# A change to a kernel

A Trainium2 kernel in raw Bass. Each change is traced through the code before it is run; then its result is given, and at the end why.

## The inputs

From the reference program:

~~~python
kernel_name = 'mk_adaln_ffn_d2_seqx_r4_9c569e'
~~~

The reference program's inputs, by name, type and shape:

~~~text
x: float32 [8, 256, 256]
itok_B_0_8: int32 [8]
itok_B_0_6: int32 [8]
L0_cond_W1: float32 [10, 256, 64]
L0_cond_b1: float32 [10, 64]
L0_cond_W2: float32 [10, 64, 256]
L0_cond_b2: float32 [10, 256]
L0_cond_gamma: float32 [10, 256]
L0_cond_beta: float32 [10, 256]
L0_ffn_w1: float32 [1024, 256]
L0_ffn_conv_w: float32 [1024, 1, 3]
L0_ffn_conv_b: float32 [1024]
L0_ffn_w2: float32 [256, 1024]
L1_cond_down_w: float32 [8, 256, 128]
L1_cond_down_b: float32 [8, 128]
L1_cond_up_w: float32 [8, 128, 256]
L1_cond_up_b: float32 [8, 256]
L1_cond_ln_g: float32 [8, 256]
L1_cond_ln_b: float32 [8, 256]
L1_ffn_router_weight: float32 [16, 256]
L1_ffn_router_bias: float32 [16]
L1_ffn_w_gate: float32 [16, 128, 256]
L1_ffn_w_up: float32 [16, 128, 256]
L1_ffn_w_down: float32 [16, 256, 128]
~~~

## The kernel

This version passes the check below. Parts that the changes do not touch are left out, as marked.

~~~python
from contextlib import ExitStack
import concourse.bass as bass
from concourse import mybir
ALU = mybir.AluOpType
ACT = mybir.ActivationFunctionType
AX_X = mybir.AxisListType.X
F32 = mybir.dt.float32
BF16 = mybir.dt.bfloat16
I32 = mybir.dt.int32
U32 = mybir.dt.uint32
P = 128
MAGIC = 1.5 * 2.0 ** 23
LN_EPS = 1e-5
QUANT_MIN = 1e-5
QMAX = 127.0
GROUPS, GROUPS_KEPT, TOP_K = 4, 2, 4
NEG_INF = -1e9
ROUTED_SCALE = 2.5
def build(nc, x, xT, id0, id1, l0_w1, l0_b1, l0_w2b2, l0_gamma, l0_beta, w1T, conv, w2T,
          l1_down, l1_down_b, l1_up, l1_up_b, l1_gamma, l1_beta, routerT, router_bias,
          gate_upT, downT, out, sent, done):
    NB, S, D = x.shape
    TOK = NB * S
    NT = TOK // P
    TB = S // P
    DK = D // P
    A0 = l0_w1.shape[2]
    A1 = l1_down.shape[2]
    F = w1T.shape[1]
    FC = F // P
    NP = FC // 2
    E = routerT.shape[1]
    HI = downT.shape[0]
    ROW = sent.shape[1]
    REGION = TOK + P
    ROUTE = [(0, 2), (2, 4), (4, 6), (6, 7), (7, 8)]
    GT = max(TB * (hi - lo) for lo, hi in ROUTE)
    PE_PAIRS = (3,)
    RT = 8
    assert A1 == P and HI == P and TB == 2 and DK == 2 and ROUTE[-1][1] == NB
    LIVE = (TOP_K * TOK + E * (P - 1)) // P
    RING = 8
    DIGITS = 5
    WORDS = (RING + 2) // DIGITS
    TILES = (LIVE + RING - 1) // RING * RING
    with ExitStack() as ctx:
        def sb(name, shape, dt=F32):
            return ctx.enter_context(nc.sbuf_tensor(name, shape, dt))
        def ps(name, cols):
            return ctx.enter_context(nc.psum_tensor(name, [P, cols], F32))
        def sem(name):
            return ctx.enter_context(nc.semaphore(name))
        p_pair = [ps(f"p_pair{n}", 512) for n in range(2)]
        p_tok = ps("p_tok", 2048)
        p_a = ps("p_a", 512)
        p_c = ps("p_c", 512)
        ident = sb("ident", [P, P])
        ones = sb("ones", [P, P])
        ones_b = sb("ones_b", [P, P], BF16)
        before = sb("before", [P, P], BF16)
        ternary1 = sb("ternary1", [P, DK, F], BF16)
        ternary2 = sb("ternary2", [P, FC, D], BF16)
        convs = sb("convs", [P, FC, 4])
        diag = sb("diag", [P, len(PE_PAIRS), 2, 3, P])
        wstat = sb("wstat", [P, 2])
        wmean = sb("wmean", [P, 2])
        wscale = sb("wscale", [P, 2])
        gate_up = sb("gate_up", [P, E, DK, 2 * HI])
        down = sb("down", [P, E, D])
        router = sb("router", [P, DK, E])
        rbias = sb("rbias", [P, E])
        xs = sb("xs", [P, NT, D])
        xTb = [sb(f"xTb{n}", [P, DK, S]) for n in range(2)]
        w1b = [sb(f"w1b{n}", [P, DK, A0]) for n in range(2)]
        w2b = [sb(f"w2b{n}", [A0 + 1, D]) for n in range(2)]
        b1b = [sb(f"b1b{n}", [A0, 1]) for n in range(2)]
        ga0 = [sb(f"ga0_{n}", [P, D]) for n in range(2)]
        be0 = [sb(f"be0_{n}", [P, D]) for n in range(2)]
        hT = sb("hT", [A0 + 1, S])
        ya = sb("ya", [P, TB, D])
        bn_a = sb("bn_a", [P, TB, 6])
        mv_a = sb("mv_a", [P, TB, 2])
        rstd_a = sb("rstd_a", [P, TB])
        q1 = sb("q1", [P, 4, TB])
        za = sb("za", [P, TB, D])
        qT = [sb(f"qT{n}", [P, DK, S], BF16) for n in range(2)]
        deq_bc = [sb(f"deq_bc{n}", [P, S]) for n in range(2)]
        gb = [sb(f"gb{n}", [P, 2, S + 2]) for n in range(2)]
        cb = [sb(f"cb{n}", [P, 2, S]) for n in range(2)]
        sbuf_s = [sb(f"act{n}", [P, FC, S]) for n in range(2)]
        q2 = sb("q2", [P, 4, TB])
        zb = sb("zb", [P, TB, F])
        q2T = sb("q2T", [P, FC, S], BF16)
        wdn = [sb(f"wdn{n}", [P, DK, A1]) for n in range(2)]
        wup = [sb(f"wup{n}", [P, D]) for n in range(2)]
        bdn = [sb(f"bdn{n}", [P, 1]) for n in range(2)]
        bup = [sb(f"bup{n}", [P, D]) for n in range(2)]
        ga1 = [sb(f"ga1_{n}", [P, D]) for n in range(2)]
        be1 = [sb(f"be1_{n}", [P, D]) for n in range(2)]
        x1b = sb("x1b", [P, TB, D])
        x1T = sb("x1T", [P, DK, S])
        zk = sb("zk", [P, S])
        yk = sb("yk", [P, TB, D])
        bn_c = sb("bn_c", [P, TB, 6])
        mv_c = sb("mv_c", [P, TB, 2])
        rstd_c = sb("rstd_c", [P, TB])
        xf = sb("xf", [P, TB, D])
        xfT = sb("xfT", [P, DK, S])
        half = sb("half", [P, NT])
        lg = sb("lg", [P, NT, E])
        score = sb("score", [P, GT, E])
        choice = sb("choice", [P, GT, E])
        g_hi = sb("g_hi", [P, GT * GROUPS, 2])
        g_two = sb("g_two", [P, GT * GROUPS, 2])
        g_t = sb("g_t", [P, 2, GT * GROUPS])
        g_sum = sb("g_sum", [P, GT, GROUPS])
        g_gt = sb("g_gt", [P, GT, GROUPS, GROUPS])
        g_ge = sb("g_ge", [P, GT, GROUPS, GROUPS])
        g_first = sb("g_first", [P, GT, GROUPS, GROUPS])
        g_rank = sb("g_rank", [P, GT, GROUPS])
        g_mask = sb("g_mask", [P, GT, GROUPS])
        g_pen = sb("g_pen", [P, GT, GROUPS])
        masked = sb("masked", [P, GT, E])
        top8 = sb("top8", [P, GT, 8])
        idx8 = sb("idx8", [P, GT, 8], U32)
        iota_e = sb("iota_e", [P, E])
        iota_region = sb("iota_region", [P, E])
        onehot = sb("onehot", [P, GT, TOP_K, E])
        picked = sb("picked", [P, GT, TOP_K, E])
        mask_b = sb("mask_b", [P, NT, E], BF16)
        wk = sb("wk", [P, GT, TOP_K])
        wsum = sb("wsum", [P, GT])
        pos = sb("pos", [P, GT, E])
# ... lines 134 to 189 left out
        N_CONST = 8 + DIGITS + GROUPS - 1
        def seq(b):
            return b // 2 + 1
        def registers(eng, table, first, count, most):
            return nc.values_load_multi_w_load_instructions(
                table[0:1, bass.ds(first, count)], engines=(eng.engine,), min_val=0, max_val=most)[1]
        def run(stage, b, *part):
            if 0 <= b < NB:
                stage(b, *part)
        def run_group(stage, b, *part):
            for h, (_, hi) in enumerate(ROUTE):
                if b == hi - 1:
                    stage(h, *part)
        def side_pairs(m):
            side = [p for p in range(NP) if p not in PE_PAIRS]
            return m // NP * len(side) + sum(p <= m % NP for p in side)
        def pe_pairs(m):
            return m + 1 - side_pairs(m)
        def tiles_of(h):
            return TB * ROUTE[h][0], TB * ROUTE[h][1]
        def send_padding(eng, first):
            eng.wait_ge(s_padr, 1)
            eng.wait_ge(s_cnt, 1)
            for e, c in enumerate(registers(eng, cnt_i, 0, E, TOK)):
                if e % 2 == first:
                    eng.dma_start(sent[bass.ds(c + e * REGION, P), :], pad[:]).then_inc(s_pad, 16)
# ... lines 216 to 272 left out
            def load_tile(u, row):
                sp.dma_start(xr[u], sent[bass.ds(row, P), :]).then_inc(s_xr[u], 16)
# ... lines 275 to 295 left out
        def _(pool):
            chain = [0]
            def link(ins):
                chain[0] += 1
                ins.then_inc(s_pool, 1)
                pool.wait_ge(s_pool, chain[0])
# ... lines 302 to 322 left out
            pool.wait_ge(s_conv_w, 16)
            for n, p in enumerate(PE_PAIRS):
                for c in range(2):
                    for k in range(3):
# ... lines 327 to 339 left out
            def rstd(b, mv, out_, ready, signal):
                pool.wait_ge(ready, b + 1)
                link(pool.tensor_scalar(out_[:], mv[:, :, 1], LN_EPS, None, ALU.add))
                pool.tensor_tensor(out_[:], out_[:], half[:, 0:TB], op=ALU.pow).then_inc(signal, 1)
            def residual_and_bias(b):
                pool.wait_ge(s_x1, TB * (b + 1))
                pool.wait_ge(s_p1[b % 2], N_P1 * seq(b))
                if b:
                    pool.wait_ge(s_yk, b)
                for j in range(TB):
                    ins = pool.tensor_tensor(x1b[:, j, :], xs[:, TB * b + j, :], bup[b % 2][:], op=ALU.add)
                ins.then_inc(s_x1b, 1)
            def send(h, k):
                lo, hi = tiles_of(h)
                if k >= hi - lo:
                    return
                t = lo + k
                pool.wait_ge(s_dest, h + 1)
                pool.wait_ge(s_rows, t + 1)
                for c in range(TOP_K):
                    pool.indirect_dma_start(
                        out=sent[:, :], in_=rows[:, t % RT, c, :], in_offset=None,
                        out_offset=bass.IndirectOffsetOnAxis(ap=dest[:, t, c:c + 1], axis=0),
                    ).then_inc(s_sent[t % RT], 16)
# ... lines 364 to 372 left out
            def give_back(n, u):
                pool.wait_ge(e_yc, n + 1)
                pool.sem_inc(e_turn, 1)
                pool.indirect_dma_start(
                    out=done[:, :], in_=yr[u], in_offset=None,
                    out_offset=bass.IndirectOffsetOnAxis(ap=home[:, u:u + 1], axis=0),
                    bounds_check=last_slot, oob_is_err=False).then_inc(s_back[u], 16)
# ... lines 380 to 383 left out
        def _(pe):
            pe.wait_ge(s_const, N_CONST)
            pe.wait_ge(s_ident, 2)
            def weight_sums():
                pe.wait_ge(s_wsum, 2)
                pe.matmul(p_pair[0][:, 0:2], ones[:], wstat[:], start=True, stop=True).then_inc(s_wtot, 1)
            p_tok_use = {"sequence": None, "places": 0}
            def adapter0_hidden(b):
                pe.wait_ge(s_x[b % 2], 32 * seq(b))
                pe.wait_ge(s_p0[b % 2], N_P0 * seq(b))
                if b:
                    pe.wait_ge(s_deq, b)
                for k in range(DK):
                    ins = pe.matmul(p_a[0:A0, 0:S], w1b[b % 2][:, k, :], xTb[b % 2][:, k, :],
                                    start=k == 0, stop=k == DK - 1)
                ins.then_inc(s_hT, 1)
            def adapter0_out(b):
                pe.wait_ge(s_hr, b + 1)
                for j in range(TB):
                    pe.matmul(p_a[:, j * D:(j + 1) * D], ident[:], xs[:, TB * b + j, :], start=True, stop=False)
                    ins = pe.matmul(p_a[:, j * D:(j + 1) * D], hT[:, j * P:(j + 1) * P], w2b[b % 2][:],
                                    start=False, stop=True)
                ins.then_inc(s_ya, 1)
            def adapter0_quant(b):
                pe.wait_ge(s_za, TB * (b + 1))
                for k in range(DK):
                    for j in range(TB):
                        ins = pe.transpose(p_a[:, k * S + j * P:k * S + (j + 1) * P], za[:, j, k * P:(k + 1) * P], ident[:])
                ins.then_inc(s_zaT, 1)
            def token_scales(b):
                pe.wait_ge(s_qT, b + 1)
                pe.wait_ge(s_q1, b + 1)
                for j in range(TB):
                    ins = pe.transpose(p_a[:, j * P:(j + 1) * P], q1[:, 2, j:j + 1].to_broadcast([P, P]), ident[:])
                ins.then_inc(s_rbT, 1)
            def up_pair(b, p):
# ... lines 420 to 423 left out
                if m >= 2:
                    pe.wait_ge(s_silu if (m - 2) % NP in PE_PAIRS else s_g, m - 1)
                for c in range(2):
                    ch = (2 * p + c) * P
# ... lines 428 to 430 left out
                ins.then_inc(s_h, 1)
            def conv_pair(b, p):
                m = NP * b + p
                if b == 0:
                    pe.wait_ge(s_diag, len(PE_PAIRS) * 6)
                pe.wait_ge(s_g, m + 1)
                for c in range(2):
                    for k in range(3):
                        ins = pe.matmul(p_pair[m % 2][:, c * S:(c + 1) * S], diag[:, PE_PAIRS.index(p), c, k, :],
                                        gb[m % 2][:, c, k:k + S], start=k == 0, stop=k == 2)
                ins.then_inc(s_conv, 1)
            def hidden_by_token(b, j):
                pe.wait_ge(s_silu, NP * (b + 1))
                if b:
                    pe.wait_ge(s_x1, TB * (b - 1) + j + 1)
                if j == 0:
                    if p_tok_use["places"]:
                        pe.wait_ge(s_dest, p_tok_use["places"])
                    p_tok_use["sequence"] = b
                for c in range(FC):
                    ins = pe.transpose(p_tok[:, j * F + c * P:j * F + (c + 1) * P],
                                       sbuf_s[b % 2][:, c, j * P:(j + 1) * P], ident[:])
                ins.then_inc(s_sT, 1)
            def quant_by_channel(b, j):
                pe.wait_ge(s_zb, TB * b + j + 1)
                for c in range(FC):
                    ins = pe.transpose(p_tok[:, j * F + c * P:j * F + (c + 1) * P], zb[:, j, c * P:(c + 1) * P], ident[:])
                ins.then_inc(s_zbT, 1)
            def ffn_out(b, j):
                pe.wait_ge(s_q2T, TB * b + j + 1)
                pe.wait_ge(s_tern, 2)
                for c in range(FC):
                    ins = pe.matmul(p_tok[:, j * F:j * F + D], q2T[:, c, j * P:(j + 1) * P], ternary2[:, c, :],
                                    start=c == 0, stop=c == FC - 1)
                ins.then_inc(s_y2, 1)
            def adapter1_in(b):
                pe.wait_ge(s_x1, TB * (b + 1))
                if b:
                    pe.wait_ge(s_lg, b)
                for k in range(DK):
                    for j in range(TB):
                        ins = pe.transpose(p_c[:, k * S + j * P:k * S + (j + 1) * P],
                                           xs[:, TB * b + j, k * P:(k + 1) * P], ident[:])
                ins.then_inc(s_x1T, 1)
            def adapter1_hidden(b):
                pe.wait_ge(s_x1Te, b + 1)
                pe.wait_ge(s_p1[b % 2], N_P1 * seq(b))
                for k in range(DK):
                    ins = pe.matmul(p_c[:, 0:S], wdn[b % 2][:, k, :], x1T[:, k, :], start=k == 0, stop=k == DK - 1)
                ins.then_inc(s_zk, 1)
            def adapter1_out(b):
                pe.wait_ge(s_zr, b + 1)
                pe.wait_ge(s_x1b, b + 1)
                for j in range(TB):
                    pe.matmul(p_c[:, j * D:(j + 1) * D], ident[:], x1b[:, j, :], start=True, stop=False)
                    ins = pe.matmul(p_c[:, j * D:(j + 1) * D], zk[:, j * P:(j + 1) * P], wup[b % 2][:],
                                    start=False, stop=True)
                ins.then_inc(s_yk, 1)
            def normed_by_width(b):
                pe.wait_ge(s_xf, b + 1)
                for k in range(DK):
                    for j in range(TB):
                        ins = pe.transpose(p_c[:, k * S + j * P:k * S + (j + 1) * P], xf[:, j, k * P:(k + 1) * P], ident[:])
                ins.then_inc(s_xfT, 1)
            def logits(b):
                pe.wait_ge(s_xfTe, b + 1)
                if b == 0:
                    pe.wait_ge(s_small, 32)
                for j in range(TB):
                    for k in range(DK):
                        ins = pe.matmul(p_c[:, j * E:(j + 1) * E], xfT[:, k, j * P:(j + 1) * P], router[:, k, :],
                                        start=k == 0, stop=k == DK - 1)
                ins.then_inc(s_lgp, 1)
            def places(h):
                lo, hi = tiles_of(h)
                n = hi - lo
                pe.wait_ge(s_mask, h + 1)
                pe.wait_ge(s_x1, TB * p_tok_use["sequence"] + 1)
                p_tok_use["places"] = h + 1
                pe.matmul(p_tok[:, 0:n * E], before[:], mask_b[:, lo:hi, :], start=True, stop=False,
                          skip_group_check=True)
                for t in range(hi - 1):
                    first = max(t + 1, lo)
                    ins = pe.matmul(p_tok[:, (first - lo) * E:n * E], ones_b[:],
                                    mask_b[:, t:t + 1, :].to_broadcast([P, hi - first, E]),
                                    start=False, stop=t == hi - 2, skip_group_check=True)
                if hi == NT:
                    for t in range(NT):
                        ins = pe.matmul(p_tok[:, n * E:n * E + E], ones_b[:], mask_b[:, t, :],
                                        start=t == 0, stop=t == NT - 1)
                ins.then_inc(s_pre, 1)
            for i in range(NB + 6):
                run(adapter0_out, i - 1)
                if i == 1:
                    weight_sums()
                run(ffn_out, i - 4, 0)
                run(quant_by_channel, i - 4, 1)
                run(conv_pair, i - 3, 3)
                run_group(places, i - 6)
                run(normed_by_width, i - 5)
                run(ffn_out, i - 4, 1)
                run(up_pair, i - 2, 1)
                run(logits, i - 5)
                run(hidden_by_token, i - 3, 0)
                run(up_pair, i - 2, 2)
                run(adapter0_quant, i - 1)
                run(hidden_by_token, i - 3, 1)
                run(token_scales, i - 1)
                run(adapter1_in, i - 4)
                run(up_pair, i - 2, 3)
                run(adapter0_hidden, i)
                run(adapter1_hidden, i - 4)
                run(quant_by_channel, i - 3, 0)
                run(adapter1_out, i - 4)
                run(up_pair, i - 1, 0)
            pe.wait_ge(s_ew, 2 * (NB - 4) * 16)
            pe.wait_ge(s_table, 1)
            def x_by_width(n, u):
                pe.wait_ge(s_xr[u], 16 * (n // RING + 1) if isinstance(n, int) else (n - u) * (16 // RING) + 16)
                if not (isinstance(n, int) and n < 2):
                    pe.wait_ge(e_xTc, n - 1)
                for k in range(DK):
                    ins = pe.transpose(p_pair[u % 2][:, k * P:(k + 1) * P], xr[u][:, k * P:(k + 1) * P], ident[:])
                ins.then_inc(e_xT, 1)
            def gate_and_up(n, u, e):
                pe.wait_ge(e_xTc, n + 1)
                if not (isinstance(n, int) and n < 2):
                    pe.wait_ge(e_h, n - 1)
                for k in range(DK):
                    ins = pe.matmul(p_tok[:, u % 2 * 512:u % 2 * 512 + 2 * HI], xTe[u % 2][:, k, :],
                                    gate_up[:, bass.ds(e, 1), k, :], start=k == 0, stop=k == DK - 1)
                ins.then_inc(e_gu, 1)
            def hidden_by_width(n, u):
                pe.wait_ge(e_h, n + 1)
                if not (isinstance(n, int) and n < 2):
                    pe.wait_ge(e_hTc, n - 1)
                pe.transpose((p_a, p_c)[u % 2][:, 0:P], he[u % 2], ident[:]).then_inc(e_hT, 1)
            def expert_out(n, u, e):
                pe.wait_ge(e_hTc, n + 1)
                if not (isinstance(n, int) and n < 2):
                    pe.wait_ge(e_yc, n - 1)
                pe.matmul(p_tok[:, 1024 + u % 2 * 512:1024 + u % 2 * 512 + D], hTe[u % 2],
                          down[:, bass.ds(e, 1), :], start=True, stop=True).then_inc(e_y, 1)
            def step(n, u, e, last=False):
                if not (last and n + 1 >= TILES):
                    x_by_width(n + 1, (u + 1) % RING)
                if not (last and n >= TILES):
                    gate_and_up(n, u, e[u + 2])
                if not (isinstance(n, int) and (n < 1 or n > TILES)):
                    hidden_by_width(n - 1, (u - 1) % RING)
                if not (isinstance(n, int) and n < 2):
                    expert_out(n - 2, (u - 2) % RING, e[u])
            def experts(i):
                words = registers(pe, t_word, i * WORDS, WORDS, E ** DIGITS - 1)
                return [(w >> (n * (E.bit_length() - 1))) & (E - 1) for w in words for n in range(DIGITS)]
            e = experts(0)
            x_by_width(0, 0)
            for n in range(RING):
                step(n, n, e)
            with pe.Fori(1, TILES // RING - 1) as i:
                e = experts(i)
                for u in range(RING):
                    step(i * RING + u, u, e)
            e = experts(TILES // RING - 1)
            for n in range(TILES - RING, TILES):
                step(n, n % RING, e, last=True)
            for u in range(2):
                step(TILES + u, u, e[RING:], last=True)
        @block.scalar
        def _(act):
            def copy(o, i_):
                return act.activation(o, i_, ACT.Copy)
            def weight_round(n, w):
                act.wait_ge(s_wscale, 1)
                act.activation(w, w, ACT.Identity, bias=MAGIC, scale=wscale[:, n:n + 1]).then_inc(s_wround, 1)
            def weight_integers(n, w, o):
                act.wait_ge(s_wclip, n + 1)
                act.activation(o[:].rearrange("p a b -> p (a b)"), w, ACT.Identity, bias=-MAGIC).then_inc(s_tern, 1)
            def conv_centre(b, p):
                m = NP * b + p
                act.wait_ge(s_g, m + 1)
                if b == 0:
                    act.wait_ge(s_conv_w, 16)
                if m >= 2:
                    act.wait_ge(s_silu, m - 1)
                for c in range(2):
                    ch = 2 * p + c
                    ins = act.activation(cb[m % 2][:, c, :], gb[m % 2][:, c, 1:S + 1], ACT.Identity,
                                         bias=convs[:, ch, 3:4], scale=convs[:, ch, 1:2])
                ins.then_inc(s_c0, 1)
            def silu(b, p):
                m = NP * b + p
                if p in PE_PAIRS:
                    act.wait_ge(s_conv, pe_pairs(m))
                else:
                    act.wait_ge(s_tap, side_pairs(m))
                if p == 0 and b >= 2:
                    act.wait_ge(s_sT, TB * (b - 1))
                if b == 1:
                    act.wait_ge(s_tern, 2)
                if p in PE_PAIRS:
                    for c in range(2):
                        ch = 2 * p + c
                        ins = act.activation(sbuf_s[b % 2][:, ch, :], p_pair[m % 2][:, c * S:(c + 1) * S], ACT.Silu,
                                             bias=convs[:, ch, 3:4])
                else:
                    ins = act.activation(sbuf_s[b % 2][:, 2 * p:2 * p + 2, :], cb[m % 2][:], ACT.Silu)
                ins.then_inc(s_silu, 1)
            def adapter0_relu(b):
                act.wait_ge(s_hT, b + 1)
                act.activation(hT[0:A0, :], p_a[0:A0, 0:S], ACT.Relu, bias=b1b[b % 2][:, 0:1]).then_inc(s_hr, 1)
            def adapter0_round(b):
                act.wait_ge(s_q1, b + 1)
                if b:
                    act.wait_ge(s_zaT, b)
                for j in range(TB):
                    act.activation(za[:, j, :], ya[:, j, :], ACT.Identity,
                                   bias=MAGIC, scale=q1[:, 1, j:j + 1]).then_inc(s_za, 1)
            def adapter0_integers(b):
                act.wait_ge(s_zaT, b + 1)
                if b >= 2:
                    act.wait_ge(s_h, NP * (b - 1))
                act.activation(qT[b % 2][:].rearrange("p k t -> p (k t)"), p_a[:, :], ACT.Identity,
                               bias=-MAGIC).then_inc(s_qT, 1)
            def token_scales(b):
                act.wait_ge(s_rbT, b + 1)
                if b >= 2:
                    act.wait_ge(s_g, NP * (b - 1))
                copy(deq_bc[b % 2][:], p_a[:, 0:S]).then_inc(s_deq, 1)
            def hidden_round(b, j):
                act.wait_ge(s_q2, TB * b + j + 1)
                if b:
                    act.wait_ge(s_zbT, TB * (b - 1) + j + 1)
                else:
                    act.wait_ge(s_tern, 1)
                act.activation(zb[:, j, :], p_tok[:, j * F:(j + 1) * F], ACT.Identity,
                               bias=MAGIC, scale=q2[:, 1, j:j + 1]).then_inc(s_zb, 1)
            def hidden_integers(b, j):
                act.wait_ge(s_zbT, TB * b + j + 1)
                if b:
                    act.wait_ge(s_y2, TB * (b - 1) + j + 1)
                act.activation(q2T[:, :, j * P:(j + 1) * P], p_tok[:, j * F:(j + 1) * F].rearrange("p (c t) -> p c t", c=FC),
                               ACT.Identity, bias=-MAGIC).then_inc(s_q2T, 1)
            def adapter1_x(b):
                act.wait_ge(s_x1T, b + 1)
                copy(x1T[:].rearrange("p k t -> p (k t)"), p_c[:, :]).then_inc(s_x1Te, 1)
            def adapter1_relu(b):
                act.wait_ge(s_zk, b + 1)
                act.activation(zk[:], p_c[:, 0:S], ACT.Relu, bias=bdn[b % 2][:, 0:1]).then_inc(s_zr, 1)
            def normed_by_width(b):
                act.wait_ge(s_xfT, b + 1)
                copy(xfT[:].rearrange("p k t -> p (k t)"), p_c[:, :]).then_inc(s_xfTe, 1)
            def normed_rows(b, j):
                act.wait_ge(s_xf, b + 1)
                t = TB * b + j
                if t >= RT:
                    act.wait_ge(s_sent[t % RT], t // RT * TOP_K * 16)
                copy(rows[:, t % RT, :, 0:D], xf[:, j:j + 1, :].to_broadcast([P, TOP_K, D])).then_inc(s_rows, 1)
            def scores(h):
                lo, hi = tiles_of(h)
                act.wait_ge(s_lg, ROUTE[h][1])
                if h:
                    act.wait_ge(s_route, h)
                act.activation(score[:, 0:hi - lo, :], lg[:, lo:hi, :], ACT.Sigmoid).then_inc(s_score, 1)
            for i in range(NB + 5):
                run(conv_centre, i - 2, 2)
                run(adapter0_relu, i)
                if i == 0:
                    weight_round(0, w1f)
                    weight_round(1, w2f)
                run(hidden_integers, i - 3, 0)
                run(hidden_round, i - 3, 1)
                run(normed_rows, i - 5, 0)
                run(normed_rows, i - 5, 1)
                run(silu, i - 2, 1)
                run(hidden_integers, i - 3, 1)
                run(silu, i - 2, 2)
                run(silu, i - 2, 3)
                run(normed_by_width, i - 4)
                run(conv_centre, i - 1, 0)
                run(adapter0_round, i)
                if i == 0:
                    weight_integers(0, w1f, ternary1)
                run(conv_centre, i - 1, 1)
                run(adapter0_integers, i)
                run_group(scores, i - 4)
                run(silu, i - 1, 0)
                run(token_scales, i)
                if i == 0:
                    weight_integers(1, w2f, ternary2)
                run(adapter1_x, i - 3)
                run(hidden_round, i - 2, 0)
                run(adapter1_relu, i - 3)
            send_padding(act, 1)
            def x_copy(n, u):
                act.wait_ge(e_xT, n + 1)
                if not (isinstance(n, int) and n < 2):
                    act.wait_ge(e_gu, n - 1)
                copy(xTe[u % 2], p_pair[u % 2][:, 0:D].rearrange("p (k t) -> p k t", k=DK)).then_inc(e_xTc, 1)
            def gate(n, u):
                act.wait_ge(e_gu, n + 1)
                if not (isinstance(n, int) and n < 2):
                    act.wait_ge(e_h, n - 1)
                act.activation(sg[u % 2], p_tok[:, u % 2 * 512:u % 2 * 512 + HI], ACT.Silu).then_inc(e_sg, 1)
            x_copy(0, 0)
            for n in range(RING):
                x_copy(n + 1, (n + 1) % RING)
                gate(n, n)
            with act.Fori(1, TILES // RING - 1) as i:
                for u in range(RING):
                    x_copy(i * RING + u + 1, (u + 1) % RING)
                    gate(i * RING + u, u)
            for n in range(TILES - RING, TILES):
                if n + 1 < TILES:
                    x_copy(n + 1, (n + 1) % RING)
                gate(n, n % RING)
            for t in range(NT):
                act.wait_ge(s_sum, t + 1)
                act.dma_start(out[t // TB, t % TB * P:(t % TB + 1) * P, :], xs[:, t, :]).then_inc(s_out[t % 4], 16)
        @block.vector
        def _(dve):
            chain = [0]
            def mark(ins):
                chain[0] += 1
                ins.then_inc(s_dve, 1)
                return chain[0]
            def link(ins):
                dve.wait_ge(s_dve, mark(ins))
            def weight_sums():
                dve.wait_ge(s_w1, 16)
                dve.tensor_reduce(wstat[:, 0:1], w1f, AX_X, ALU.add, apply_absolute_value=True).then_inc(s_wsum, 1)
                dve.wait_ge(s_w2, 16)
                dve.tensor_reduce(wstat[:, 1:2], w2f, AX_X, ALU.add, apply_absolute_value=True).then_inc(s_wsum, 1)
            def weight_means():
                dve.wait_ge(s_wtot, 1)
                link(dve.tensor_scalar(wmean[:], p_pair[0][:, 0:2], 1.0 / (F * D), QUANT_MIN, ALU.mult, ALU.max))
                dve.reciprocal(wscale[:], wmean[:]).then_inc(s_wscale, 1)
            def weight_clip(n, w):
                dve.wait_ge(s_wround, n + 1)
                dve.tensor_scalar(w, w, MAGIC - 1.0, MAGIC + 1.0, ALU.max, ALU.min).then_inc(s_wclip, 1)
            def stats(y, bn, mv, ready):
                for j in range(TB):
                    n = mark(dve.bn_stats(bn[:, j, :], y[:, j * D:(j + 1) * D]))
                dve.wait_ge(s_dve, n)
                for j in range(TB):
                    ins = dve.bn_aggr(mv[:, j, :], bn[:, j, :])
                ins.then_inc(ready, 1)
            def norm(x_, y, o, mv, rs, ga, be):
                for j in range(TB):
                    n = mark(dve.scalar_tensor_tensor(y[:, j, :], x_[:, j * D:(j + 1) * D], mv[:, j, 0:1], ga[:],
                                                      ALU.subtract, ALU.mult))
                dve.wait_ge(s_dve, n)
                for j in range(TB):
                    ins = dve.scalar_tensor_tensor(o[:, j, :], y[:, j, :], rs[:, j:j + 1], be[:], ALU.mult, ALU.add)
                return ins
            def scales(q, w_mean, signal):
                link(dve.tensor_scalar(q[:, 3, :], q[:, 0, :], QUANT_MIN, 1.0 / QMAX, ALU.max, ALU.mult))
                dve.tensor_scalar(q[:, 2, :], q[:, 3, :], w_mean, None, ALU.mult)
                dve.reciprocal(q[:, 1, :], q[:, 3, :]).then_inc(signal, 1)
            def adapter0_stats(b):
                dve.wait_ge(s_ya, b + 1)
                if b:
                    dve.wait_ge(s_rsa, b)
                stats(p_a, bn_a, mv_a, s_mva)
            def adapter0_norm(b):
                dve.wait_ge(s_rsa, b + 1)
                if b:
                    dve.wait_ge(s_za, TB * b)
                    dve.wait_ge(s_rbT, b)
                link(norm(p_a, ya, ya, mv_a, rstd_a, ga0[b % 2], be0[b % 2]))
                link(dve.tensor_reduce(q1[:, 0, :], ya[:], AX_X, ALU.max, apply_absolute_value=True))
                scales(q1, wmean[:, 0:1], s_q1)
            def dequant_pair(b, p):
                m = NP * b + p
                dve.wait_ge(s_h, m + 1)
                if m == 0:
                    dve.wait_ge(s_const, N_CONST)
                if m % NP == 0:
                    dve.wait_ge(s_deq, b + 1)
                if m >= 2 and (m - 2) % NP in PE_PAIRS:
                    dve.wait_ge(s_conv, pe_pairs(m - 2))
                elif m >= 2:
                    dve.wait_ge(s_c0, side_pairs(m - 2))
                    dve.wait_ge(s_tap, side_pairs(m - 2))
                dve.tensor_tensor(gb[m % 2][:, :, 1:S + 1], p_pair[m % 2][:, :].rearrange("p (c t) -> p c t", c=2),
                                  deq_bc[b % 2][:].rearrange("p (a t) -> p a t", a=1).to_broadcast([P, 2, S]),
                                  ALU.mult).then_inc(s_g, 1)
            def conv_sides(b, p):
                m = NP * b + p
                dve.wait_ge(s_c0, side_pairs(m))
# ... lines 821 to 832 left out
            def hidden_scales(b, j):
                q = q2[:, :, j:j + 1]
                dve.wait_ge(s_sT, TB * b + j + 1)
                if b:
                    dve.wait_ge(s_zb, TB * (b - 1) + j + 1)
                link(dve.tensor_reduce(q[:, 0, :], p_tok[:, j * F:(j + 1) * F], AX_X, ALU.max, apply_absolute_value=True))
                scales(q, wmean[:, 1:2], s_q2)
            def hidden_residual(b, j):
                dve.wait_ge(s_y2, TB * b + j + 1)
                t = TB * b + j
                dve.scalar_tensor_tensor(xs[:, t, :], p_tok[:, j * F:j * F + D], q2[:, 2, j:j + 1],
                                         xs[:, t, :], ALU.mult, ALU.add).then_inc(s_x1, 1)
            def adapter1_stats(b):
                dve.wait_ge(s_yk, b + 1)
                if b:
                    dve.wait_ge(s_rsc, b)
                stats(p_c, bn_c, mv_c, s_mvc)
            def adapter1_norm(b):
                dve.wait_ge(s_rsc, b + 1)
                if b:
                    dve.wait_ge(s_xfT, b)
                    dve.wait_ge(s_rows, TB * b)
                norm(p_c, yk, xf, mv_c, rstd_c, ga1[b % 2], be1[b % 2]).then_inc(s_xf, 1)
            def keep_logits(b):
                dve.wait_ge(s_lgp, b + 1)
                dve.tensor_copy(lg[:, TB * b:TB * b + TB, :].rearrange("p t e -> p (t e)"),
                                p_c[:, 0:TB * E]).then_inc(s_lg, 1)
# ... lines 860 to 888 left out
                def wide(a):
                    return a.rearrange("p t (g a) -> p (t g) a", a=1).to_broadcast([P, n_g, per])
                flat = masked_.rearrange("p t (g a) -> p (t g) a", g=GROUPS)
                link(dve.tensor_tensor(flat, choice_.rearrange("p t (g a) -> p (t g) a", g=GROUPS), wide(g_mask_), ALU.mult))
                link(dve.tensor_tensor(flat, flat, wide(g_pen_), ALU.add))
                for t in range(n_t):
                    n = mark(dve.max(top8[:, t, :], masked[:, t, :]))
                dve.wait_ge(s_dve, n)
                for t in range(n_t):
                    n = mark(dve.max_index(idx8[:, t, :], top8[:, t, :], masked[:, t, :]))
                dve.wait_ge(s_dve, n)
                link(dve.tensor_tensor(onehot_, iota_e[:].rearrange("p (a b e) -> p a b e", a=1, b=1).to_broadcast([P, n_t, TOP_K, E]),
                                       idx8_[:, :, 0:TOP_K].rearrange("p t (k a) -> p t k a", a=1).to_broadcast([P, n_t, TOP_K, E]), ALU.is_equal))
                with nc.allow_low_precision(reason="a sum that is 0 or 1 is exact in bfloat16"):
                    dve.tensor_reduce(mask_b[:, lo:hi, :], onehot_.rearrange("p t k e -> p t e k"), AX_X, ALU.add).then_inc(s_mask, 1)
                link(dve.tensor_tensor(picked_, onehot_, score_.rearrange("p t (a e) -> p t a e", a=1).to_broadcast([P, n_t, TOP_K, E]), ALU.mult))
                link(dve.tensor_reduce(wk_, picked_, AX_X, ALU.add))
                link(dve.tensor_reduce(wsum_, wk_, AX_X, ALU.add))
                link(dve.tensor_scalar(wsum_, wsum_, 1e-20, None, ALU.add))
                link(dve.reciprocal(wsum_, wsum_))
                dve.scalar_tensor_tensor(wk_, wk_, ROUTED_SCALE, wsum_.rearrange("p (t a) -> p t a", a=1).to_broadcast(
                    [P, n_t, TOP_K]), ALU.mult, ALU.mult).then_inc(s_route, 1)
            def destinations(h):
                lo, hi = tiles_of(h)
                n_t = hi - lo
                onehot_, picked_, pos_, dest_ = (a[:, 0:n_t] for a in (onehot, picked, pos, dest_f))
                dve.wait_ge(s_route, h + 1)
                for t in range(lo, hi):
                    if t >= RT:
                        dve.wait_ge(s_sent[t % RT], t // RT * TOP_K * 16)
                for t in range(lo, hi):
                    if t == lo or t % RT == 0:
                        to = min(hi, (t // RT + 1) * RT)
                        r = slice(t % RT, t % RT + to - t)
                        mark(dve.tensor_copy(rows[:, r, :, D + 1], wk[:, t - lo:to - lo, :]))
                        mark(dve.tensor_copy(rows[:, r, :, D].bitcast(I32), slot_id[:, t:to, :]))
                dve.wait_ge(s_pre, h + 1)
                if hi == NT:
                    expert_counts()
                link(dve.tensor_tensor(pos_, p_tok[:, 0:n_t * E].rearrange("p (t e) -> p t e", t=n_t),
                                       iota_region[:].rearrange("p (a e) -> p a e", a=1).to_broadcast([P, n_t, E]), ALU.add))
                link(dve.tensor_tensor(picked_, onehot_, pos_.rearrange("p t (a e) -> p t a e", a=1).to_broadcast(
                    [P, n_t, TOP_K, E]), ALU.mult))
                link(dve.tensor_reduce(dest_, picked_, AX_X, ALU.add))
                dve.tensor_copy(dest[:, lo:hi, :], dest_).then_inc(s_dest, 1)
            def expert_counts():
                lo, hi = tiles_of(-1)
                mark(dve.tensor_copy(cnt[:, 0, :], p_tok[0:1, (hi - lo) * E:(hi - lo) * E + E]))
                dve.tensor_copy(cnt_i[:], p_tok[0:1, (hi - lo) * E:(hi - lo) * E + E]).then_inc(s_cnt, 1)
            def tile_list():
                link(dve.tensor_scalar(cnt[:, 1, :], cnt[:, 0, :], 1.0 / P, 0.5 - 0.5 / P, ALU.mult, ALU.add))
                link(dve.tensor_scalar(cnt[:, 1, :], cnt[:, 1, :], MAGIC, None, ALU.add))
                link(dve.tensor_scalar(cnt[:, 1, :], cnt[:, 1, :], MAGIC, None, ALU.subtract))
                dve.tensor_scalar(cnt[:, 3, :], cnt[:, 1, :], -float(P), float(REGION), ALU.mult, ALU.add)
                link(dve.tensor_tensor_scan(cnt[:, 2, :], cnt[:, 1, :], zrow[:], 0.0, ALU.add, ALU.add))
                full = [1, TILES, E]
                link(dve.tensor_tensor(t_mask, tj[:].rearrange("p (t a) -> p t a", a=1).to_broadcast(full),
                                       cnt[:, 2:3, :].to_broadcast(full), ALU.is_ge))
                link(dve.tensor_reduce(t_f[:, 0, :], t_mask, AX_X, ALU.add))
                link(dve.tensor_scalar(t_exp[:, 2:2 + TILES], t_f[:, 0, :], float(E - 1), None, ALU.min))
                for w in range(WORDS):
                    digits = t_exp[:, w * DIGITS:w * DIGITS + TILES].rearrange("a (g r) -> a g r", r=RING)[:, :, 0:DIGITS]
                    n = mark(dve.tensor_tensor(t_digit[:, :, w, :], digits, t_place[:], ALU.mult))
                dve.wait_ge(s_dve, n)
                link(dve.tensor_reduce(t_sum[:], t_digit[:], AX_X, ALU.add))
                link(dve.tensor_tensor(t_prod, t_mask, cnt[:, 3:4, :].to_broadcast(full), ALU.mult))
                link(dve.tensor_reduce(t_f[:, 1, :], t_prod, AX_X, ALU.add))
                link(dve.scalar_tensor_tensor(t_f[:, 1, :], tj[:], float(P), t_f[:, 1, :], ALU.mult, ALU.add))
                link(dve.tensor_scalar(t_f[:, 1, :], t_f[:, 1, :], float(E * REGION), None, ALU.min))
                link(dve.tensor_copy(t_word[:], t_sum[:].rearrange("a g w -> a (g w)")))
                dve.tensor_copy(t_row[:], t_f[:, 1, :]).then_inc(s_table, 1)
            for i in range(NB + 5):
                run(dequant_pair, i - 2, 3)
                run_group(choose, i - 5)
                run(adapter1_stats, i - 4)
                run(conv_sides, i - 2, 2)
                if i == 0:
                    weight_sums()
                run(adapter0_stats, i)
                if i == 0:
                    weight_means()
                run(hidden_residual, i - 3, 0)
                run(adapter1_norm, i - 4)
                run(dequant_pair, i - 1, 0)
                run_group(destinations, i - 5)
                run(adapter0_norm, i)
                if i == 0:
                    weight_clip(0, w1f)
                    weight_clip(1, w2f)
                run(hidden_residual, i - 3, 1)
                run(dequant_pair, i - 1, 1)
                run(conv_sides, i - 1, 0)
                run(keep_logits, i - 4)
                run(hidden_scales, i - 2, 0)
                run(dequant_pair, i - 1, 2)
                run(conv_sides, i - 1, 1)
                run(hidden_scales, i - 2, 1)
            tile_list()
            def hidden(n, u):
                dve.wait_ge(e_sg, n + 1)
                dve.wait_ge(s_xr[u], 16 * (n // RING + 1) if isinstance(n, int) else (n - u) * (16 // RING) + 16)
                if not (isinstance(n, int) and n < 2):
                    dve.wait_ge(e_hT, n - 1)
                dve.scalar_tensor_tensor(he[u % 2], sg[u % 2], xr[u][:, D + 1:D + 2],
                                         p_tok[:, u % 2 * 512 + HI:u % 2 * 512 + 2 * HI], ALU.mult, ALU.mult).then_inc(e_h, 1)
                if not (isinstance(n, int) and n < RING):
                    dve.wait_ge(s_back[u], 16 * (n // RING) if isinstance(n, int) else (n - u) * (16 // RING))
                dve.tensor_copy(home[:, u:u + 1], xr[u][:, D:D + 1].bitcast(I32)).then_inc(e_home, 1)
            def hidden_copy(n, u):
                dve.wait_ge(e_hT, n + 1)
                if not (isinstance(n, int) and n < 2):
                    dve.wait_ge(e_y, n - 1)
                dve.tensor_copy(hTe[u % 2], (p_a, p_c)[u % 2][:, 0:P]).then_inc(e_hTc, 1)
            def out_copy(n, u):
                dve.wait_ge(e_y, n + 1)
                dve.tensor_copy(yr[u], p_tok[:, 1024 + u % 2 * 512:1024 + u % 2 * 512 + D]).then_inc(e_yc, 1)
            def step(n, u):
                if not (isinstance(n, int) and n >= TILES):
                    hidden(n, u)
                if not (isinstance(n, int) and (n < 1 or n > TILES)):
                    hidden_copy(n - 1, (u - 1) % RING)
                if not (isinstance(n, int) and n < 2):
                    out_copy(n - 2, (u - 2) % RING)
            for n in range(2 * RING):
                step(n, n % RING)
            with dve.Fori(2, TILES // RING) as i:
                for u in range(RING):
                    step(i * RING + u, u)
            for n in range(TILES, TILES + 2):
                step(n, n % RING)
            for t in range(NT):
                dve.wait_ge(s_slots[t % 4], 16 * (t // 4 + 1))
                sl = slots[t % 4][:, 0]
                link(dve.tensor_tensor(sl[:, 0:2, :], sl[:, 0:2, :], sl[:, 2:4, :], ALU.add))
                link(dve.tensor_tensor(sl[:, 0, :], sl[:, 0, :], sl[:, 1, :], ALU.add))
                dve.tensor_tensor(xs[:, t, :], xs[:, t, :], sl[:, 0, :], ALU.add).then_inc(s_sum, 1)
def kernel(**inputs):
    import numpy as _np
    import concourse.bacc as _bacc
    from concourse import mybir as _mybir
    from concourse.bass_utils import run_bass_kernel_spmd as _run
    i = {k: _np.asarray(v) for k, v in inputs.items()}
    F, D = i["L0_ffn_w1"].shape
    conv = _np.concatenate([i["L0_ffn_conv_w"][:, 0, :], i["L0_ffn_conv_b"][:, None]], axis=1)
    E = i["L1_ffn_w_gate"].shape[0]
    NB, S, _ = i["x"].shape
    arrays = {
        "x": i["x"],
        "xT": i["x"].reshape(NB * S, D).T,
        "id0": i["itok_B_0_8"][None, :],
        "id1": i["itok_B_0_6"][None, :],
        "l0_w1": i["L0_cond_W1"],
        "l0_b1": i["L0_cond_b1"],
        "l0_w2b2": _np.concatenate([i["L0_cond_W2"], i["L0_cond_b2"][:, None, :]], axis=1),
        "l0_gamma": i["L0_cond_gamma"],
        "l0_beta": i["L0_cond_beta"],
        "w1T": i["L0_ffn_w1"].T,
        "conv": conv.reshape(F // 128, 128, 4).transpose(1, 0, 2),
        "w2T": i["L0_ffn_w2"].T,
        "l1_down": i["L1_cond_down_w"],
        "l1_down_b": i["L1_cond_down_b"],
        "l1_up": i["L1_cond_up_w"],
        "l1_up_b": i["L1_cond_up_b"],
        "l1_gamma": i["L1_cond_ln_g"],
        "l1_beta": i["L1_cond_ln_b"],
        "routerT": i["L1_ffn_router_weight"].T,
        "router_bias": i["L1_ffn_router_bias"],
        "gate_upT": _np.concatenate([i["L1_ffn_w_gate"].transpose(0, 2, 1), i["L1_ffn_w_up"].transpose(0, 2, 1)], axis=2),
        "downT": i["L1_ffn_w_down"].transpose(2, 0, 1),
    }
    arrays = {f"in_{k}": _np.ascontiguousarray(v) for k, v in arrays.items()}
    nc = _bacc.Bacc("TRN2", target_bir_lowering=False, num_devices=1)
    f32 = _mybir.dt.float32
    args = [nc.dram_tensor(k, v.shape, _mybir.dt.from_np(v.dtype), kind="ExternalInput").ap() for k, v in arrays.items()]
    args.append(nc.dram_tensor("out_0", i["x"].shape, f32, kind="ExternalOutput").ap())
    args.append(nc.dram_tensor("sent", (E * (NB * S + 128) + 128, D + 2), f32, kind="Internal").ap())
    args.append(nc.dram_tensor("done", (4 * NB * S, D), f32, kind="Internal").ap())
    build(nc, *args)
    r = _run(nc, [arrays], core_ids=[0])
    return r.results[0]["out_0"]
~~~

## The check

Each version is built for the chip and then run in the instruction-level simulator with its race detector on. The run must end, and the outputs must be finite and agree with the reference within bounds. A version can fail by a data race, a semaphore race, a deadlock, NaN or inf, wrong values, a read of memory that it has not written, or a refusal by the build. The simulator fills memory that was never written with NaN and refuses most reads of bytes that still belong to an earlier tile. The race detector takes semaphore waits and drains, with what follows from them, as order. Queue order serves between TensorE's matmuls and transposes, except in the row-tile case below; on another engine it does not order a compute instruction's write after an earlier compute instruction's read, whatever the distance. It also counts as data races, when nothing orders them, two engines on one PSUM bank and 32-partition quadrant, reads included; two matmuls from different row tiles of one tiling mode into one bank and quadrant; and two Pool instructions in which different Q7 cores both read or both write the same 16 partitions, the cores being counted from each operand's start partition. A wait on an engine's compute instruction covers its earlier compute instructions. Most reads of SBUF or PSUM bytes last written under another tensor's name are refused, padding included.

## Change 1, to the kernel above

~~~diff
--- before.py
+++ after.py
@@ -35,7 +35,7 @@
     REGION = TOK + P
     ROUTE = [(0, 2), (2, 4), (4, 6), (6, 7), (7, 8)]
     GT = max(TB * (hi - lo) for lo, hi in ROUTE)
-    PE_PAIRS = (3,)
+    PE_PAIRS = (1, 3)
     RT = 8
     assert A1 == P and HI == P and TB == 2 and DK == 2 and ROUTE[-1][1] == NB
     LIVE = (TOP_K * TOK + E * (P - 1)) // P
@@ -533,6 +533,7 @@
                 run(logits, i - 5)
                 run(hidden_by_token, i - 3, 0)
                 run(up_pair, i - 2, 2)
+                run(conv_pair, i - 2, 1)
                 run(adapter0_quant, i - 1)
                 run(hidden_by_token, i - 3, 1)
                 run(token_scales, i - 1)
@@ -702,7 +703,6 @@
                 run(hidden_round, i - 3, 1)
                 run(normed_rows, i - 5, 0)
                 run(normed_rows, i - 5, 1)
-                run(silu, i - 2, 1)
                 run(hidden_integers, i - 3, 1)
                 run(silu, i - 2, 2)
                 run(silu, i - 2, 3)
@@ -711,13 +711,13 @@
                 run(adapter0_round, i)
                 if i == 0:
                     weight_integers(0, w1f, ternary1)
-                run(conv_centre, i - 1, 1)
                 run(adapter0_integers, i)
                 run_group(scores, i - 4)
                 run(silu, i - 1, 0)
                 run(token_scales, i)
                 if i == 0:
                     weight_integers(1, w2f, ternary2)
+                run(silu, i - 1, 1)
                 run(adapter1_x, i - 3)
                 run(hidden_round, i - 2, 0)
                 run(adapter1_relu, i - 3)
@@ -981,7 +981,6 @@
                 run(keep_logits, i - 4)
                 run(hidden_scales, i - 2, 0)
                 run(dequant_pair, i - 1, 2)
-                run(conv_sides, i - 1, 1)
                 run(hidden_scales, i - 2, 1)
             tile_list()
             def hidden(n, u):
~~~

### Trace

1. Hunks in order.
 - `PE_PAIRS = (1, 3)`: resizes `diag`, changes `side_pairs`/`pe_pairs`, the branches in `up_pair`, `dequant_pair` and `silu`, and the `s_diag` target.
 - PE: `conv_pair(i-2, 1)` added after `up_pair(i-2, 2)`; touches `gb[1]`, `p_pair[1]`, `s_g`, `s_conv`.
 - ACT: `silu(i-2, 1)` removed; `conv_centre(i-1, 1)` removed (`cb[1]`, `s_c0`); `silu(i-1, 1)` added after `token_scales(i)`.
 - DVE: `conv_sides(i-1, 1)` removed (`s_tap`).

2. Counts. `p_tok` has 2048 columns for TB=2 rows of F, so F=1024, FC=8, NP=4. `side` becomes [0, 2]. `side_pairs(m)` for m=0..7 is 1,1,2,2,3,3,4,4; `pe_pairs(m)` is 0,1,1,2,2,3,3,4. Each is the number of its kind up to m.

3. Are increments issued in that order? PE convs: (0,1) at i=2; (0,3) then (1,1) at i=3; (1,3) then (2,1) at i=4. ACT silus: (0,0),(0,1) at i=1; (0,2),(0,3) at i=2, then (1,0),(1,1). Centres: (0,0) at i=1, then (0,2) at the top of i=2 before (1,0). `conv_sides` calls run likewise: (0,0), (0,2), (1,0). All in m order, so the thresholds name the right instruction. The removed calls take only pair 1's increments away.

4. `diag` grows from 1 to 2 pairs: 2*3*128*4 = 3072 bytes more per partition. Allocation lines are partly left out, so no total can be formed. The wait `s_diag >= len(PE_PAIRS) * 6` is 12; the pool loops run 2*2*3 = 12 times, with the body left out. The first conv executed is (0,1), with b == 0, so it takes the wait itself. `PE_PAIRS.index(1)` is 0, inside the shape.

5. Is `p_pair[1]` safe for pair (b,1), m=4b+1? `up_pair` writes it after `s_silu >= 4b`, silu (b-1,3). `dequant_pair` reads it and raises `s_g` to 4b+2; `conv_pair` waits for m+1 = 4b+2 before overwriting. `silu` waits `s_conv >= pe_pairs(m)` = 2b+1. `up_pair(b,3)` has (m-2)%4 = 1 in PE_PAIRS and waits `s_silu >= 4b+2`, exactly silu (b,1). Each handover of the bank is closed. The intervening `up_pair(b,2)` uses `p_pair[0]`. The conv's two groups share a bank, but group c=0 ends before c=1 starts, so clearing its bits costs nothing (the Trainium skill's PSUM page).

6. `gb[1]`: `dequant_pair(b,3)` takes the first branch, `s_conv >= pe_pairs(4b+1)` = 2b+1, covering the sole remaining reader. `dequant_pair(b,1)` waits 2b, conv (b-1,3). `dequant_pair(b,2)` waits `side_pairs(4b)` = 2b+1 on both `s_c0` and `s_tap`; (b,0) waits 2b. The edge columns are ordered for PE through `s_const`, whose writers are left out; pair 3 reads the same columns.

7. `cb[0]` alone remains. `conv_centre(b,2)` waits `s_silu >= 4b+1`, (b,0) done; `conv_centre(b,0)` waits 4b-1, (b-1,2) done. Both silus precede on ACT, so neither wait blocks. `conv_sides` is partly left out.

8. `sbuf_s` writes: silu (b,1) follows silu (b,0), which took `s_sT >= 2(b-1)`; `hidden_by_token` still waits for 4(b+1). For b=1 `s_tern >= 2` is taken. The bias `convs` was covered by `s_conv_w` in the earlier `conv_centre(0,0)`.

9. Can the new early silu deadlock? Middle trip b=3: ACT at i=4 waits for conv (3,1), in PE trip 5 after `adapter0_out(4)`, `ffn_out(1,*)`, conv (2,3), `up_pair(3,1)`, `hidden_by_token(2,0)`, `up_pair(3,2)`. Those need DVE trip 4 up to `dequant_pair(3,1)` and silu (2,3), all before ACT's new wait. ACT's `token_scales(4)` precedes it and needs PE's `token_scales(4)`, later than conv (3,1) but before `up_pair(3,3)`, the first PE wait on silu (3,1). Between them `hidden_by_token(2,1)` and `adapter1_in(1)` need silu (2,3), `hidden_residual(1,1)` and `keep_logits(0)`, also reachable.

10. DVE side: `keep_logits(0)` follows `conv_sides(3,0)`, which needs `conv_centre(3,0)`, early in ACT trip 4. `scores` needs only `keep_logits`. `dequant_pair(3,3)` opens DVE trip 5 and needs `up_pair(3,3)`, hence silu (3,1), whose chain holds nothing from DVE trip 5. No cycle appears.

11. Ends: conv (0,1) at i=2 needs `dequant_pair(0,1)`, which has m=1 and no reuse wait. The last, (7,1), runs at PE i=9 and ACT i=8, inside both ranges; s_silu ends at 32 and s_conv at 16.

12. Values: three diagonal taps plus bias in Silu equal centre plus sides plus bias, apart from fp32 rounding.

13. Forecast: a pass. The riskiest access is the conv overwriting `p_pair[1]` and its later reuse, closed by `pe.wait_ge(s_g, m + 1)` and the `s_silu` branch of `up_pair`. Remaining doubt lies in space and the omitted pool body.

Verdict before the run: it passes the check (chance of passing: 88 in 100).

### Result

The version passed the check. It also gave the right result on a Trainium2 chip.

## Why change 1 passed

A near version deadlocked:

~~~text
DeadlockException: Deadlock detected!
simulate(): machine quiescent with 23 timeline(s) still parked — deadlock:
  core 0 I-1207: parked on SemWait { wait: SyncWait { sync_type: semaphore, id: 124, ant_name: Some("s_mva"), wait_mode: sem_ge_imm, wait_value: Some(3), wait_reg: None }, receive_overhead_ns: 35 }
  core 0 I-1643: parked on SemWait { wait: SyncWait { sync_type: semaphore, id: 138, ant_name: Some("s_silu"), wait_mode: sem_ge_imm, wait_value: Some(2), wait_reg: None }, receive_overhead_ns: 29 }
[cut]
~~~

From that version to this one:

~~~diff
--- before.py
+++ after.py
@@ -534,9 +534,9 @@
                 run(hidden_by_token, i - 3, 0)
                 run(up_pair, i - 2, 2)
+                run(conv_pair, i - 2, 1)
                 run(adapter0_quant, i - 1)
                 run(hidden_by_token, i - 3, 1)
                 run(token_scales, i - 1)
                 run(adapter1_in, i - 4)
-                run(conv_pair, i - 2, 1)
                 run(up_pair, i - 2, 3)
                 run(adapter0_hidden, i)
@@ -704,5 +704,4 @@
                 run(normed_rows, i - 5, 0)
                 run(normed_rows, i - 5, 1)
-                run(silu, i - 2, 1)
                 run(hidden_integers, i - 3, 1)
                 run(silu, i - 2, 2)
@@ -719,4 +718,5 @@
                 if i == 0:
                     weight_integers(1, w2f, ternary2)
+                run(silu, i - 1, 1)
                 run(adapter1_x, i - 3)
                 run(hidden_round, i - 2, 0)
~~~

The tightest place is the ACT position of `silu`(b, 1). In `up_pair`, pair (0, 3) has m = 3 and m - 2 = 1, now in `PE_PAIRS`, so PE waits for `s_silu` >= 2: silu (0, 1). That wait comes in PE trip 2, before `run(adapter0_hidden, i)` with i = 2.

In the near version silu (0, 1) stood in ACT trip 2, behind `run(adapter0_relu, i)`, which waits `s_hT` >= 3 from that same `adapter0_hidden`(2). PE needed the silu, and ACT needed PE to pass `up_pair`(0, 3). The message shows a wait on `s_silu` at 2, likely this PE wait, and one on `s_mva` at 3, likely Pool's `rstd` waiting downstream for sequence 2.

Here `run(silu, i - 1, 1)` puts silu (0, 1) at the end of ACT trip 1, ahead of that relu. Its producer, conv (0, 1), and PE's `token_scales`(1) both precede `up_pair`(0, 3) on PE, so the circle is open. Whether the silu move would do without the PE move was not run; the cycle traced does not pass through the conv's place. The rule comes from the code: each engine's program reaches its waits in order, so a wait must not sit ahead of what its producer needs. The message confirms the deadlock.

The trace in hindsight. The forecast was right. Step 9 decided it: it named `up_pair(3,3)` as the first PE wait on silu (3,1) and followed both queues to it. It did not name the `adapter0_relu` and `adapter0_hidden` link that closed the near version's circle, and step 13 ranked bank reuse above this placement.

Step 10 is false in "`scores` needs only `keep_logits`": for h > 0 it also waits `s_route` >= h. For h = 1 that comes from `choose`(0) in DVE trip 6, before ACT's trip 7, so no circle follows there.

The counts in steps 2 to 7 and 11 recompute. Steps 4, 6 and 7 leaned on left-out allocations, `diag` loops, edge writers or `conv_sides`; the pass settles space and the check's view of them.

To carry over. When work moves to another engine in a software-pipelined kernel, list what each engine must pass in its queue before the new producer and before its first consumer, including unrelated stages such as a later sequence's relu, and look for a circle at the first trip where the reuse wait applies.
